# A change to a kernel

A Trainium2 kernel in raw Bass. Each change is traced through the code before it is run; then its result is given, and at the end why.

## The inputs

The reference program's inputs, by name, type and shape:

~~~text
x: float32 [3125, 256]
src: int32 [53125]
dst: int32 [53125]
edge_attr_3: float32 [53125, 3]
L0_gnn_W: float32 [256, 256]
L0_gnn_a_src: float32 [8, 32]
L0_gnn_a_dst: float32 [8, 32]
L0_gnn_edge_W: float32 [256, 3]
L0_gnn_edge_b: float32 [256]
L0_gnn_bias: float32 [256]
L1_gnn_W1l: float32 [256, 256]
L1_gnn_b1l: float32 [256]
L1_gnn_W1r: float32 [256, 256]
L1_gnn_W2l: float32 [256, 256]
L1_gnn_b2l: float32 [256]
L1_gnn_W2r: float32 [256, 256]
L1_gnn_W3l: float32 [256, 256]
L1_gnn_b3l: float32 [256]
L1_gnn_W3r: float32 [256, 256]
L2_gnn_W: float32 [256, 256]
L2_gnn_b: float32 [256]
L3_gnn_W0: float32 [256, 256]
L3_gnn_al0: float32 [4, 64]
L3_gnn_ar0: float32 [4, 64]
L3_gnn_b0: float32 [256]
L3_gnn_W1: float32 [256, 256]
L3_gnn_al1: float32 [4, 64]
L3_gnn_ar1: float32 [4, 64]
L3_gnn_b1: float32 [256]
~~~

## The kernel

This version passes the check below. Parts that the changes do not touch are left out, as marked.

~~~python
import concourse.bass as bass
from concourse import mybir
from contextlib import ExitStack
F32 = mybir.dt.float32
I32 = mybir.dt.int32
BF16 = mybir.dt.bfloat16
ALU = mybir.AluOpType
ACT = mybir.ActivationFunctionType
AX = mybir.AxisListType
N, E, D = 3125, 53125, 256
P = 128
FC = D // P
TILES = -(-E // P)
TILES += -TILES % 32
PAD_E = TILES * P
NPAD = -(-N // (5 * P)) * 5 * P
CW = 4 * P
CHUNKS = [(0, P)] + [(lo, CW) for lo in range(P, NPAD, CW)]
NCH = len(CHUNKS)
ROW_OF = [lo // P for lo, _ in CHUNKS]
ROWS = NPAD // P
WIDE = NPAD + P
BIG = 1.0e30
EPS = 1e-5
TW = D + 16
T = 8
NG = TILES // T
SLOTS = T + 1
LAYERS = [("gat_edge", 8, D + 16), ("sum", 0, D), ("sum", 0, D), ("sum", 0, D), ("sum", 0, D),
          ("gat", 4, D + 8), ("gat", 4, D + 8)]
NL = len(LAYERS)
ATT = [l for l in range(NL) if LAYERS[l][0] != "sum"]
LN_STAGES = [0, 3, 4, 6]
ROOT_STAGES = [0, 1, 2, 3]
# ... lines 35 to 44 stand in the diff
HEAD = D // 8 + 1
ASIDE = 16 * (4 + 3 * 4)
SUM_BUFS = 4
ROW_BUFS = [SUM_BUFS] * NL
PENS = 3 * P + 1
TQ = TILES // 4
PARTS = 3
# ... lines 52 to 55 left out
def gnn_program(nc, a, out, stop):
    last_stage = NL - 1 if stop is None else stop
    ctx = ExitStack()
    with ctx:
        def sb(name, shape, dt=F32):
            return ctx.enter_context(nc.sbuf_tensor(name, shape, dt))
        def sem(name):
            return ctx.enter_context(nc.semaphore(name))
        xT = sb("xT", [P, FC, NPAD])
        rT = sb("rT", [P, FC, NPAD])
        acc = sb("acc", [P, FC, WIDE])
        den = sb("den", [9, WIDE])
        inv = sb("inv", [9, 2, CW])
# ... lines 69 to 71 left out
        norm = sb("norm", [P, NPAD])
        w_table = [sb(f"w_table{s}", [P, FC, TW if s in (0, 5, 6) else D]) for s in range(NL)]
# ... lines 74 to 78 left out
        iota = sb("iota", [P, T * P])
        rank = sb("rank", [P, 1])
        ident16 = sb("ident16", [P, P], BF16)
        mean_w = sb("mean_w", [P, P])
# ... lines 83 to 86 left out
        head_col = {8: sb("head_col8", [P, FC, 8]), 4: sb("head_col4", [P, FC, 4])}
        deg_row = sb("deg_row", [9, P])
# ... lines 89 to 91 left out
        last = sb("last", [1, NG], I32)
        windows = sb("windows", [1, NG], I32)
        local = sb("local", [P, TILES])
        tile_at = sb("tile_at", [TQ, 4], I32)
        rows = sb("rows", [P, 4 * T * TW])
# ... lines 97 to 99 left out
        split = sb("split", [P, 2, 4, 4 * PARTS], BF16)
# ... lines 101 to 127 left out
        sum_hot = attr_all[:, :].rearrange("p (b t n) -> p b t n", b=2, t=T)
# ... lines 129 to 136 left out
        carry_row = sb("carry_row", [1, 2 * (8 * SLOTS + 1)])
        carry_th = sb("carry_th", [1, 2, 64])
# ... lines 139 to 156 stand in the diff
        sum_ps = [[ps[:, 2 + 2 * b + f, 0:P] for f in range(FC)] for b in range(2)]
        sums_ps = [ps[:, 2 + 2 * b:4 + 2 * b, 0:P] for b in range(2)]
# ... lines 159 to 174 left out
        tables = [nc.dram_tensor(f"table{l}", (NPAD, LAYERS[l][2]), F32, kind="Internal").ap() for l in range(NL)]
        scores = {l: nc.dram_tensor(f"scores{l}", (NPAD, 4 * PARTS), BF16, kind="Internal").ap() for l in (5, 6)}
# ... lines 177 to 181 left out
        loaded = sem("loaded")
        consts = sem("consts")
        built = sem("built")
# ... lines 185 to 201 left out
        split_ready = sem("split_ready")
# ... lines 203 to 208 left out
        tile_ready = sem("tile_ready")
# ... lines 210 to 234 left out
        inv_ready = sem("inv_ready")
        den_bc = sem("den_bc")
        v_ready = sem("v_ready")
        mean_ready = sem("mean_ready")
        c_ready = sem("c_ready")
# ... lines 240 to 242 left out
        rstd_ready = sem("rstd_ready")
        std_ready = sem("std_ready")
        to_act = sem("to_act")
        from_act = sem("from_act")
        st_ready = sem("st_ready")
        root_ready = sem("root_ready")
        root_held = sem("root_held")
        deg_held = sem("deg_held")
        mean_held = sem("mean_held")
# ... lines 252 to 262 stand in the diff
            def enter(self, i, per):
                self.i, self.per, self.k = i, per, 0
# ... lines 265 to 272 left out
            def wait(self, at):
                self.eng.wait_ge(self.s, at)
# ... lines 275 to 280 left out
        def wait_alone(eng, s, value):
            eng.wait_ge(s, value)
            eng.sem_inc(passed, 1)
        def pair_loop(eng, step):
            for par in range(2):
                step(par, 0, par)
            with eng.Fori(1, NG // 2 - 1) as i:
                for par in range(2):
                    step(2 * i + par, i, par)
            for par in range(2):
                step(NG - 2 + par, NG // 2 - 1, par)
# ... lines 292 to 307 left out
        def row_banks(i, s, last):
            nk = CHUNKS[i][1] // P
            if s in ROOT_STAGES and not last:
                return [(6 + k // 2, range(k, min(k + 2, nk))) for k in range(0, nk, 2)]
            return [(4 + k, range(k, k + 1)) for k in range(nk)]
        def further_windows(eng, g, body):
            n = eng.value_load(windows[0:1, bass.ds(g, 1)], min_val=1, max_val=T)
            with eng.If(n > 1):
# ... lines 316 to 339 stand in the diff
            return rows[:, at:at + T * W].rearrange("p (t w) -> p t w", t=T)
        def rows_landed(eng, l, par, h):
            eng.wait_ge(src_landed[par], LANDED_BEFORE[l][par] + (h + 1) * 16 * T)
        def gat_loop(eng, step, chain=None, per=0):
# ... lines 344 to 365 left out
        def edge_pe(pe, l, turns, sum_turns):
            mm = nc.tensor.matmul
# ... lines 368 to 492 left out
        def sum_pe(pe, l, turns, sum_turns):
            mm = nc.tensor.matmul
            pe.wait_ge(row_out, ROWS * (l + 1))
            mean = l in MEAN_LAYERS
# ... lines 497 to 506 left out
                return ins
# ... lines 508 to 514 stand in the diff
                node_sums_of(par).then_inc(node_ready, 1)
# ... lines 516 to 528 left out
        def gat_pe(pe, l, turns, sum_turns):
            mm = nc.tensor.matmul
# ... lines 531 to 628 left out
        def node_pe(pe, s):
            mm = nc.tensor.matmul
            cb, rb = NCH * (s + 1), ROWS * (s + 1)
            last = s == last_stage
# ... lines 633 to 637 left out
            if s in LN_STAGES:
                lb = NCH * LN_STAGES.index(s)
            def source(i):
                lo, n = CHUNKS[i]
# ... lines 642 to 674 stand in the diff
                pe.wait_ge(sq_ready, lb + i + 1)
                if i > 0:
                    pe.wait_ge(st_ready, NCH * s + i)
                for k in range(n // P):
                    for f in range(FC):
                        ins = mm(ps[:, 2, k:k + 1], t[i % 2][:, f, k * P:(k + 1) * P], mean_w[:, 0:1],
                                 start=f == 0, stop=f == 1)
                ins.then_inc(var_ready, 1)
# ... lines 683 to 689 stand in the diff
                    pe.wait_ge(root_held, NCH * ROOT_STAGES.index(s) + i)
                wr = w_root[s + 1] if s < 3 else w_table[4]
                x = source(i)
                for f in range(FC):
# ... lines 694 to 704 stand in the diff
                        ins = table_row(x, k, ps[:, b, (k - held[0]) * D:(k - held[0]) * D + w])
                    ins.then_inc(row_ready, len(held))
            def table_row(x, k, into):
# ... lines 708 to 710 left out
                else:
                    for f in range(FC):
# ... lines 713 to 747 stand in the diff
            def hot(g, par, half):
                if half == 0:
                    if isinstance(g, int) and g == 0:
                        act.wait_ge(consts, CONSTS)
# ... lines 752 to 761 left out
            def encoded(m, q):
                at = 4 * m + q
                act.wait_ge(enc_ready, at + 1)
                if not (isinstance(at, int) and at < 2):
                    act.wait_ge(prod_ready, at - 1)
# ... lines 767 to 855 left out
        def sum_act(act, l):
            def step(g, h, par):
                act.wait_ge(windows_done, NG * l + g - 1)
                wait_alone(act, node_ready, NG * l + g + 1)
                if l == MEAN_LAYERS[0]:
                    nc.scalar.activation(mean_of[:, bass.ds(g, 1)], ps[:, 0, par:par + 1], ACT.Copy).then_inc(mean_held, 1)
# ... lines 862 to 865 left out
        def node_act(act, s):
            cb, rb = NCH * (s + 1), ROWS * (s + 1)
            last = s == last_stage
            w = D if last else LAYERS[s + 1][2]
            if s in LN_STAGES:
                lb = NCH * LN_STAGES.index(s)
            if s in FROM_ACT_STAGES:
                fb = NCH * FROM_ACT_STAGES.index(s)
# ... lines 874 to 902 stand in the diff
                    for f in range(FC):
                        if s < 3:
                            ins = nc.scalar.activation(acc[:, f, lo:lo + n], ps[:, 4 + f, 0:n], ACT.Identity,
                                                       bias=bias[:, s + 1, f:f + 1])
# ... lines 907 to 935 stand in the diff
            TH = T * H
# ... lines 937 to 939 left out
            def turned_hots(x, j, h):
                par, turn = pair_of(j, h)
                dve.wait_ge(high_landed[par], 16 * (turn + 1))
                V.tensor_scalar(edge_turned[:, par, :, :].rearrange("p t e -> p (t e)"), high_row[:, par, :], rank[:, 0:1],
                                None, ALU.is_equal).then_inc(edge_turned_ready, 1)
            def products(m, q):
                at = 4 * m + q
                dve.wait_ge(enc_copied, at + 1)
                dve.wait_ge(h_ready, at + 1)
                V.tensor_tensor(prod[:, q % 2, :, :], enc[:, q % 2, :, :], h_ps[:, :, H:TW], ALU.mult).then_inc(prod_ready, 1)
# ... lines 950 to 1094 left out
        def sum_dve(dve, l, turns, sum_turns):
            V = nc.vector
            node_reg = dve.alloc_register(f"node{l}")
            def make_onehot(g, k, w, par):
                return V.tensor_scalar(sum_hot[:, par % 2, k, :], iota[:, 0:P] if w is None else iota[:, bass.ds(w * P, P)],
                                       local[:, bass.ds(g * T + k, 1)], None, ALU.is_equal)
# ... lines 1101 to 1103 left out
            def add_group(g, par):
# ... lines 1105 to 1128 left out
                dve.sem_inc(windows_done, 1)
                dve.sem_inc(rows_free, 1)
            def hot_group(g, par):
# ... lines 1132 to 1145 stand in the diff
            V = nc.vector
            H = 4
# ... lines 1148 to 1152 left out
            def turned_hots(n, j, h):
                par, turn = pair_of(j, h)
                tables_landed(dve, l, par, turn)
                V.tensor_scalar(turned_hot[:, par, :, :].rearrange("p t e -> p (t e)"), high_row[:, par, :], rank[:, 0:1],
                                None, ALU.is_equal).then_inc(turned_hot_ready, 1)
            def edge_scores(n, b, h):
# ... lines 1159 to 1161 left out
                V.scalar_tensor_tensor(al3[:, 0:TH], al[:, 0:TH], 0.2, al[:, 0:TH], ALU.mult, ALU.max).then_inc(al_ready, 1)
# ... lines 1163 to 1262 left out
            ch.flat()
            gat_loop(dve, step, ch, GAT_STEPS)
# ... lines 1265 to 1271 stand in the diff
            if s in LN_STAGES:
                lb = NCH * LN_STAGES.index(s)
            if s in FROM_ACT_STAGES:
                fb = NCH * FROM_ACT_STAGES.index(s)
            def both(x):
                return x.unsqueeze(1).broadcast_to([P, FC, x.shape[-1]])
            def reciprocals(i):
                if s not in ATT or i >= NCH:
# ... lines 1280 to 1288 stand in the diff
                    dve.wait_ge(st_ready, NCH * s + i - 1)
                if s in DEN_STAGES:
                    dve.wait_ge(den_bc, NCH * DEN_STAGES.index(s) + i + 1)
                if s in ATT:
                    ch.then(V.tensor_tensor(x, acc[:, :, lo:lo + n], ps[:, 0:FC, 0:n], ALU.mult))
                    for f in range(FC):
                        ins = V.scalar_tensor_tensor(x[:, f, :], x[:, f, :], bias[:, s, f:f + 1],
                                                     (rT if s == 6 else xT)[:, f, lo:lo + n], ALU.add, ALU.add)
                    if s == 0:
                        ins.then_inc(v_ready, 1)
                    else:
# ... lines 1300 to 1306 stand in the diff
            def elu(i, into):
                n = CHUNKS[i][1]
                return V.scalar_tensor_tensor(into, t[i % 2][:, :, 0:n], -1.0, u[i % 2][:, :, 0:n], ALU.add, ALU.max)
            def residual(i):
                if s not in (4, 6):
                    return
                lo, n = CHUNKS[i]
                x, r = u[i % 2][:, :, 0:n], xT[:, :, lo:lo + n]
                dve.wait_ge(from_act, fb + i + 1)
                if s == 6:
                    ch.then(elu(i, x))
                V.tensor_tensor(x, t[i % 2][:, :, 0:n] if s == 4 else x, r, ALU.add).then_inc(v_ready, 1)
            def centred(i):
# ... lines 1320 to 1332 stand in the diff
            def normed(i):
                lo, n = CHUNKS[i]
                x = xT[:, :, lo:lo + n]
# ... lines 1336 to 1373 stand in the diff
                    if i >= 4:
                        dve.wait_ge(row_ready, rb + ROW_OF[i - 3])
                    V.tensor_scalar((u + t)[i % 4][:, :, 0:n], acc[:, :, lo:lo + n], 0.0, None, ALU.max).then_inc(st_ready, 1)
# ... lines 1377 to 1383 left out
        def _(sp):
            n_loads = [0]
# ... lines 1386 to 1392 stand in the diff
            load(last[:, :], a["last_row"])
# ... lines 1394 to 1411 stand in the diff
            sp.dma_start(pen_rows.rearrange("(p j) w -> p j w", j=4), pens_of_tile).then_inc(aside, 16)
            for j in range(2):
                sp.dma_start(pen_ends[j:j + 1, :].rearrange("o (p k) -> (o p) k", k=4), ends_of_tile[:, j, :]).then_inc(aside, 16)
            for k in range(PARTS):
                for j in range(PARTS):
                    at = 4 * (PARTS * k + j)
                    sp.dma_start(attr_parts[at:at + 4, :].rearrange("c (b n) -> (c b) n", n=ATTR), attr_part[:, k, :]).then_inc(aside, 16)
                sp.dma_start(w_edge_parts[k], w_edge_part[:, k, :]).then_inc(aside, 16)
            sp.wait_ge(aside, ASIDE)
            sp.dma_start(w_enc[:, :], w_edge_parts.rearrange("k c d -> (k c) d").unsqueeze(0).broadcast_to([PARTS, PARTS * 4, D])
                         ).then_inc(aside, 16)
            def high_of(x, par):
                sp.dma_start(high_row[:, par, :], in_tiles[bass.ds(x, 1), :].partition_broadcast(P)).then_inc(high_landed[par], 16)
            def edge_tables(x, h, par):
# ... lines 1426 to 1444 left out
                for j in range(2):
                    at = (2 * par + j) * 8 * SLOTS
# ... lines 1447 to 1449 left out
            for l in ATT:
# ... lines 1451 to 1453 left out
                def seg(g, h, par, l=l, H=H):
                    sp.wait_ge(seg_free, NG * ATT.index(l) + g + 1)
                    sp.dma_start(pens[0:T * H, par, :],
                                 pen_rows[bass.ds(g * T, T), :].unsqueeze(1).broadcast_to([T, H, PENS])).then_inc(seg_landed[par], 16)
                    for j in range(2):
                        at = (2 * par + j) * H * SLOTS
                        sp.dma_start(gat_pen_row[0:1, at:at + H * SLOTS].rearrange("o (h s) -> o h s", h=H)[:, :, 1 - j:SLOTS - j],
                                     pen_ends[j:j + 1, bass.ds(g * T, T)].unsqueeze(1)
                                     .broadcast_to([1, H, T])).then_inc(seg_landed[par], 16)
                    sp.dma_start(high_row[:, par, :], in_tiles[bass.ds(g, 1), :].partition_broadcast(P)).then_inc(seg_landed[par], 16)
# ... lines 1464 to 1474 stand in the diff
            one_left.then(nc.gpsimd.memset(ident[:, :], 0.0))
            one_left.then(nc.gpsimd.affine_select(out=ident[:, :], in_=ident[:, :], compare_op=ALU.not_equal, fill=1.0,
# ... lines 1477 to 1487 left out
            for H in (8, 4):
                band(head_of[H][:, :, :], [[P, FC], [1, P]], 0, -(D // H), D // H)
                band(head_col[H][:, :, :], [[P, FC], [-(D // H), H]], 0, 1, D // H)
# ... lines 1491 to 1504 stand in the diff
                    splitting.then(nc.gpsimd.tensor_copy(to[:, :, 4:8], rest[:, 0, :, :]))
                    splitting.then(nc.gpsimd.tensor_tensor(rest[:, 1, :, :], rest[:, 0, :, :], to[:, :, 4:8], ALU.subtract))
                    nc.gpsimd.tensor_copy(to[:, :, 8:12], rest[:, 1, :, :]).then_inc(split_ready, 1)
            for l in range(n_edge_layers):
# ... lines 1509 to 1515 stand in the diff
                            near_of_tile[:, j, :], None, scores[l].rearrange("n (w o) -> (n w) o", o=1),
                            bass.IndirectOffsetOnAxis(ap=tile_at[:, j:j + 1], axis=0)).then_inc(near_gathered, 16)
                for g in range(NG):
# ... lines 1519 to 1523 left out
                    for k in range(T):
                        pool.indirect_dma_start(
                            src_rows(l, par)[:, k, :], None, tables[l][:, :],
                            bass.IndirectOffsetOnAxis(ap=src_idx[:, g * T + k:g * T + k + 1], axis=0)
                            ).then_inc(src_landed[par], 16)
# ... lines 1529 to 1554 stand in the diff
                elif LAYERS[l][0] == "gat":
# ... lines 1556 to 1560 left out
        def _(dve):
            V = nc.vector
            ch = Steps(dve, dve_step)
            dve.sem_inc(added, 1)
            V.memset(mean_w[:, :], 1.0 / D)
            V.memset(eps[:, :], EPS)
            V.memset(unit[:, :], 1.0)
# ... lines 1568 to 1575 stand in the diff
            ch.then(V.tensor_tensor(windows[:, :], last[:, :], base[0:1, :], ALU.subtract))
            ch.then(V.tensor_scalar(windows[:, :], windows[:, :], 7, None, ALU.arith_shift_right))
            ch.then(V.tensor_scalar(windows[:, :], windows[:, :], 1.0, None, ALU.add))
# ... lines 1579 to 1600 left out
            V.tensor_scalar(ends_of_tile, ends_of_tile, -BIG, None, ALU.mult)
            ch.then(V.tensor_scalar(pens_of_tile, pens_of_tile, -BIG, None, ALU.mult))
            for j in range(2):
# ... lines 1604 to 1625 stand in the diff
            V.memset(acc[:, :, :], 0.0)
            for l in range(n_edge_layers):
                dve.wait_ge(row_out, ROWS * (l + 1))
# ... lines 1629 to 1640 left out
def lay_out(x, src, dst, edge_attr_3, **w):
# ... lines 1642 to 1653 left out
    seg = np.stack([dst_p[t * P:t * P + P + 2] for t in range(TILES)])
# ... lines 1655 to 1689 left out
~~~

## The check

Each version is built for the chip and then run in the instruction-level simulator with its race detector on. The run must end, and the outputs must be finite and agree with the reference within bounds. A version can fail by a data race, a semaphore race, a deadlock, NaN or inf, wrong values, a read of memory that it has not written, or a refusal by the build. The simulator fills memory that was never written with NaN and refuses most reads of bytes that still belong to an earlier tile.

## Change 1, to the kernel above

~~~diff
--- before.py
+++ after.py
@@ -35,10 +35,12 @@
 MEAN_LAYERS = [1, 2, 3]
 DEN_STAGES = [0, 3, 5, 6]
 FROM_ACT_STAGES = [3, 4, 5, 6]
-LOADS = 27
+LOADS = 18
 LOADED = 16 * LOADS
 CONSTS = 4 + 3 * 5
-TABLE_SEM = [16 * NCH * (s + max(0, s - 5)) for s in range(NL + 1)]
+STORES = [[0, 0]]
+for _c in range(NCH * (NL + 1)):
+    STORES.append([v + (32 if _c // NCH in (5, 6) else 16) * (b == _c % 2) for b, v in enumerate(STORES[-1])])
 SEG_BEFORE = {0: 0, 5: 24 * NG, 6: 56 * NG}
 SEG_LOADS = {0: 48, 5: 64, 6: 64}
 ATTR = 4 * PAD_E // P
@@ -139,18 +141,22 @@
         rescale = sb("rescale", [8, 1])
         resc_f = [sb(f"resc_f{p}", [P, FC]) for p in range(2)]
         resc_h = [sb(f"resc_h{p}", [8, 1]) for p in range(2)]
-        part = [rows[:, i * FC * CW:(i + 1) * FC * CW].rearrange("p (f n) -> p f n", f=FC) for i in range(5)]
-        u, t = [part[0], part[2]], [part[1], part[3]]
-        diag = [part[4][:, 0, :], part[4][:, 1, :]]
+        part = [rows[:, i * FC * CW:(i + 1) * FC * CW].rearrange("p (f n) -> p f n", f=FC) for i in range(4)]
+        u, t = [part[0], part[1]], [part[2], part[3]]
         st = part[3]
+        diag = rows[:, 4 * FC * CW:4 * FC * CW + CW]
+        scaled_at = 4 * FC * CW + CW + 2 * 4 * D
+        scaled = [rows[:, scaled_at + b * FC * CW:scaled_at + (b + 1) * FC * CW].rearrange("p (f n) -> p f n", f=FC) for b in range(2)]
         inv_row = den[0:1, :]
+        def tb(w, b):
+            at = 4 * FC * CW + CW + b * 4 * w
+            return rows[:, at:at + 4 * w].rearrange("p (k w) -> p k w", k=4)
         dst_by_group = rT[0:NG, 0, 0:T * P].bitcast(I32)
         in_tile = rT[0:NG, 0, T * P:T * P + T * P // 2].bitcast(BF16)
         first_of_tile = rT[0:NG, 0, 2 * T * P + 16:2 * T * P + 24].bitcast(I32)
         seg_of_tile = rT[0:TQ, 1, 0:4 * (P + 2)].bitcast(I32).rearrange("p (j w) -> p j w", j=4)
         ends_of_tile = rT[0:TQ, 0, 2 * T * P:2 * T * P + 8].rearrange("p (j k) -> p j k", j=2)
         pens_of_tile = rT[0:TQ, 1, 640:640 + 4 * PENS].rearrange("p (j w) -> p j w", j=4)
-        tb = [rows[:, 5 * FC * CW + b * 4 * TW:5 * FC * CW + (b + 1) * 4 * TW].rearrange("p (k w) -> p k w", k=4) for b in range(2)]
         ps = ctx.enter_context(nc.psum_tensor("ps", [P, 8, 512], F32))
         h_ps = ps[:, 0:2, 0:TW]
         enc_ps = ps[:, 4, 0:2 * D].rearrange("p (t d) -> p t d", t=2)
@@ -252,11 +258,11 @@
         inverse_ready = sem("inverse_ready")
         row_ready = sem("row_ready")
         row_out = sem("row_out")
-        table_written = sem("table_written")
-        tb_free = sem("tb_free")
+        stored = [sem("stored0"), sem("stored1")]
         passed = sem("passed")
         built_pe = sem("built_pe")
-        out_written = sem("out_written")
+        score_loaded = [sem("score_loaded0"), sem("score_loaded1")]
+        x_loaded = [sem(f"x_loaded{i}") for i in range(NCH)]
         class Steps:
             def __init__(self, eng, s):
                 self.eng, self.s, self.base, self.k, self.i, self.per = eng, s, 0, 0, 0, 0
@@ -316,24 +322,32 @@
                 with eng.Fori(1, n) as w:
                     body(w)
             eng.end_ifs()
+        def tables_stored(eng, c):
+            if c >= 0:
+                eng.wait_ge(stored[c % 2], STORES[c + 1][c % 2])
         def store_tables(sp, s):
             last = s == last_stage
+            def inverse_out(i):
+                if s == 0 and i < NCH:
+                    lo, n = CHUNKS[i]
+                    sp.wait_ge(inv_ready, i + 1)
+                    sp.dma_start(inv_row[:, lo:lo + n], inv[8:9, i % 2, 0:n]).then_inc(deg_held, 16)
+            inverse_out(0)
+            inverse_out(1)
             for i, (lo, n) in enumerate(CHUNKS):
                 nk, b = n // P, (NCH * (s + 1) + i) % 2
+                inverse_out(i + 2)
                 sp.wait_ge(row_out, ROWS * (s + 1) + lo // P + nk)
-                if last:
-                    sp.dma_start(out[lo:lo + n, :].rearrange("(k p) w -> p k w", p=P), tb[b][:, 0:nk, 0:D]).then_inc(out_written, 16)
-                    sp.wait_ge(out_written, 16 * i + 16)
-                else:
-                    w = LAYERS[s + 1][2]
-                    sp.dma_start(tables[s + 1][lo:lo + n, :].rearrange("(k p) w -> p k w", p=P),
-                                 tb[b][:, 0:nk, 0:w]).then_inc(table_written, 16)
-                    if s + 1 in scores:
-                        sp.wait_ge(split_ready, NCH * (s - 4) + i + 1)
-                        sp.dma_start(scores[s + 1][lo:lo + n, :].rearrange("(k p) w -> p k w", p=P),
-                                     split[:, b, 0:nk, :]).then_inc(table_written, 16)
-                    sp.wait_ge(table_written, TABLE_SEM[s + 1] + (TABLE_SEM[s + 2] - TABLE_SEM[s + 1]) // NCH * (i + 1))
-                sp.sem_inc(tb_free, 1)
+                w = D if last else LAYERS[s + 1][2]
+                to = out if last else tables[s + 1]
+                sp.dma_start(to[lo:lo + n, :].rearrange("(k p) w -> p k w", p=P), tb(w, b)[:, 0:nk, :]).then_inc(stored[b], 16)
+                if not last and s + 1 in scores:
+                    sp.wait_ge(split_ready, NCH * (s - 4) + i + 1)
+                    sp.dma_start(scores[s + 1][lo:lo + n, :].rearrange("(k p) w -> p k w", p=P),
+                                 split[:, b, 0:nk, :]).then_inc(stored[b], 16)
+            if last:
+                for c in (NCH * (s + 2) - 2, NCH * (s + 2) - 1):
+                    tables_stored(sp, c)
         def src_rows(l, par):
             kind, _, W = LAYERS[l]
             at = par * T * (W if kind == "sum" else TW)
@@ -508,7 +522,7 @@
             def sum_group(g, h, par):
                 rows_landed(pe, l, par, h)
                 pe.wait_ge(windows_done, NG * l + g - 1)
-                pe.wait_ge(tile_ready, TILES * (l - 1) + (g + 1) * T)
+                pe.wait_ge(tile_ready, NG * (l - 1) + g + 1)
                 if l == MEAN_LAYERS[0]:
                     pe.wait_ge(inverse_ready, g + 1)
                     turned_inverse(ps[:, 0, par:par + 1], inverse_row[par % 2])
@@ -642,33 +656,29 @@
                 if s in (1, 2):
                     return (u + t)[i % 4][:, :, 0:n]
                 if s == 3 and not last:
-                    return t[i % 2][:, :, 0:n]
+                    return scaled[i % 2][:, :, 0:n]
                 return (rT if s == 5 else xT)[:, :, lo:lo + n]
             def factors(i):
+                if s not in DEN_STAGES or i >= NCH:
+                    return
                 lo, n = CHUNKS[i]
-                if s in ATT:
+                if i > 0 and s == 0:
+                    pe.wait_ge(v_ready, lb + i)
+                elif i > 0:
+                    pe.wait_ge(to_act, NCH * FROM_ACT_STAGES.index(s) + i)
+                if s == 3:
+                    ins = mm(ps[:, 0, 0:n], deg_row[:, :], den[0:9, lo:lo + n], start=True, stop=True)
+                else:
                     H = LAYERS[s][1]
                     pe.wait_ge(inv_ready, NCH * ATT.index(s) + i + 1)
-                    if i > 0 and s in LN_STAGES:
-                        pe.wait_ge(c_ready, lb + i)
-                    elif i > 0:
-                        pe.wait_ge(to_act, NCH * FROM_ACT_STAGES.index(s) + i)
                     for f in range(FC):
                         ins = mm(ps[:, f, 0:n], head_of[H][:, f, :], inv[0:H, i % 2, 0:n], start=True, stop=True)
-                if s == 0:
-                    if i > 0:
-                        pe.wait_ge(deg_held, i)
-                    ins = mm(ps[:, 3, 0:n], deg_row[:, :], inv[:, i % 2, 0:n], start=True, stop=True)
-                if s == 3:
-                    if i > 0:
-                        pe.wait_ge(to_act, NCH * FROM_ACT_STAGES.index(s) + i)
-                    ins = mm(ps[:, 3, 0:n], deg_row[:, :], den[0:9, lo:lo + n], start=True, stop=True)
                 ins.then_inc(den_bc, 1)
             def mean(i):
                 n = CHUNKS[i][1]
                 pe.wait_ge(v_ready, lb + i + 1)
                 for f in range(FC):
-                    ins = mm(ps[:, 0, 0:n], mean_w[:, :], u[i % 2][:, f, 0:n], start=f == 0, stop=f == 1)
+                    ins = mm(ps[:, 3, 0:n], mean_w[:, :], u[i % 2][:, f, 0:n], start=f == 0, stop=f == 1)
                 ins.then_inc(mean_ready, 1)
             def variance(i):
                 n = CHUNKS[i][1]
@@ -683,7 +693,7 @@
             def spread_rstd(i):
                 n = CHUNKS[i][1]
                 pe.wait_ge(diag_ready, lb + i + 1)
-                mm(ps[:, 2, 0:n], mean_w[:, :], diag[i % 2][:, 0:n], start=True, stop=True).then_inc(rstd_ready, 1)
+                mm(ps[:, 2, 0:n], mean_w[:, :], diag[:, 0:n], start=True, stop=True).then_inc(rstd_ready, 1)
             def roots(i):
                 n = CHUNKS[i][1]
                 if i > 0:
@@ -694,11 +704,9 @@
                     for k in range(FC):
                         ins = mm(ps[:, 4 + f, 0:n], wr[:, k, f * P:(f + 1) * P], x[:, k, :], start=k == 0, stop=k == 1)
                 ins.then_inc(root_ready, 1)
-            def table_rows(i, ks):
+            def table_rows(i):
                 x = source(i)
                 for b, held in row_banks(i, s, last):
-                    if held[0] not in ks:
-                        continue
                     if i > 0:
                         pe.wait_ge(row_out, rb + min(ROW_OF[i], ROW_OF[i - 1] + held[-1] + 1))
                     for k in held:
@@ -713,35 +721,31 @@
                         ins = mm(into, x[:, f, k * P:(k + 1) * P], w_table[s + 1][:, f, 0:w],
                                  start=f == 0, stop=f == 1)
                 return ins
+            factors(0)
             if s in LN_STAGES:
                 for x in range(NCH + 2):
-                    if x < NCH and s in DEN_STAGES:
-                        factors(x)
                     if 0 <= x - 1 < NCH:
                         variance(x - 1)
+                    factors(x + 1)
+                    if x < NCH:
+                        mean(x)
+                    if 0 <= x - 1 < NCH:
+                        spread_rstd(x - 1)
                     if x >= 2:
                         pe.wait_ge(st_ready, NCH * s + x - 1)
                         if root:
                             roots(x - 2)
-                    if x < NCH:
-                        mean(x)
-                    if x >= 2:
-                        table_rows(x - 2, (0, 1))
-                    if 0 <= x - 1 < NCH:
-                        spread_rstd(x - 1)
-                    if x >= 2:
-                        table_rows(x - 2, (2, 3))
+                        table_rows(x - 2)
             else:
-                if s == 5:
-                    factors(0)
                 for i in range(NCH):
-                    if s == 5 and i + 1 < NCH:
-                        factors(i + 1)
+                    factors(i + 1)
                     if s >= 0:
                         pe.wait_ge(st_ready, NCH * s + i + 1)
+                    else:
+                        pe.wait_ge(x_loaded[i], 16)
                     if root:
                         roots(i)
-                    table_rows(i, range(4))
+                    table_rows(i)
         def edge_act(act, l):
             H = 8
             TH = T * H
@@ -874,29 +878,25 @@
             def squares(i):
                 n = CHUNKS[i][1]
                 act.wait_ge(c_ready, lb + i + 1)
-                if s == 3 and i > 1:
-                    act.wait_ge(row_ready, rb + ROW_OF[i - 1])
                 nc.scalar.activation(t[i % 2][:, :, 0:n], u[i % 2][:, :, 0:n], ACT.Square).then_inc(sq_ready, 1)
             def stds(i):
                 nk = CHUNKS[i][1] // P
                 act.wait_ge(var_ready, lb + i + 1)
                 nc.scalar.activation(std[:, i % 2, 0:nk], ps[:, 2, 0:nk], ACT.Sqrt, bias=eps[:, :]).then_inc(std_ready, 1)
             def middle(i):
+                if s not in FROM_ACT_STAGES or i >= NCH:
+                    return
                 lo, n = CHUNKS[i]
-                if s == 0:
-                    act.wait_ge(den_bc, i + 1)
-                    nc.scalar.activation(inv_row[:, lo:lo + n], ps[0:1, 3, 0:n], ACT.Copy).then_inc(deg_held, 1)
-                if s in FROM_ACT_STAGES:
-                    act.wait_ge(to_act, fb + i + 1)
+                act.wait_ge(to_act, fb + i + 1)
                 if s == 3:
-                    nc.scalar.activation(norm[:, lo:lo + n], norm[:, lo:lo + n], ACT.Sqrt).then_inc(from_act, 1)
+                    ins = nc.scalar.activation(norm[:, lo:lo + n], norm[:, lo:lo + n], ACT.Sqrt)
                 if s == 4:
                     for f in range(FC):
                         ins = nc.scalar.activation(t[i % 2][:, f, 0:n], u[i % 2][:, f, 0:n], ACT.Relu, bias=bias[:, 4, f:f + 1])
-                    ins.then_inc(from_act, 1)
                 if s in (5, 6):
-                    nc.scalar.activation(t[i % 2][:, :, 0:n], t[i % 2][:, :, 0:n], ACT.Exp).then_inc(from_act, 1)
-            def outward(i):
+                    ins = nc.scalar.activation(t[i % 2][:, :, 0:n], t[i % 2][:, :, 0:n], ACT.Exp)
+                ins.then_inc(from_act, 1)
+            def roots_out(i):
                 lo, n = CHUNKS[i]
                 if s in ROOT_STAGES and not last:
                     act.wait_ge(root_ready, NCH * ROOT_STAGES.index(s) + i + 1)
@@ -907,29 +907,35 @@
                         else:
                             ins = nc.scalar.activation(acc[:, f, lo:lo + n], ps[:, 4 + f, 0:n], ACT.Copy)
                     ins.then_inc(root_held, 1)
-                act.wait_ge(tb_free, cb + i + 1)
-                for b, held in row_banks(i, s, last):
+            def rows_out(i, half):
+                banks = row_banks(i, s, last)
+                cut = (len(banks) + 1) // 2
+                if half == 0:
+                    tables_stored(act, cb + i - 2)
+                for b, held in banks[:cut] if half == 0 else banks[cut:]:
                     act.wait_ge(row_ready, rb + ROW_OF[i] + held[-1] + 1)
-                    nc.scalar.activation(tb[(cb + i) % 2][:, held[0]:held[-1] + 1, 0:w],
+                    nc.scalar.activation(tb(w, (cb + i) % 2)[:, held[0]:held[-1] + 1, :],
                                          ps[:, b, 0:len(held) * w].rearrange("p (k w) -> p k w", k=len(held)),
                                          ACT.Copy).then_inc(row_out, len(held))
+            middle(0)
             if s in LN_STAGES:
                 for x in range(NCH + 2):
                     if 0 <= x - 1 < NCH:
-                        squares(x - 1)
+                        stds(x - 1)
                     if x < NCH:
-                        middle(x)
-                    if 0 <= x - 1 < NCH:
-                        stds(x - 1)
+                        squares(x)
                     if x >= 2:
-                        outward(x - 2)
+                        roots_out(x - 2)
+                        rows_out(x - 2, 0)
+                    middle(x + 1)
+                    if x >= 2:
+                        rows_out(x - 2, 1)
             else:
-                if s == 5:
-                    middle(0)
                 for i in range(NCH):
-                    if s == 5 and i + 1 < NCH:
-                        middle(i + 1)
-                    outward(i)
+                    roots_out(i)
+                    rows_out(i, 0)
+                    middle(i + 1)
+                    rows_out(i, 1)
         def edge_dve(dve, l, ch, turns, sum_turns):
             V = nc.vector
             H = 8
@@ -1132,14 +1138,14 @@
                 if l == MEAN_LAYERS[0]:
                     node = V.value_load(base[0:1, bass.ds(g, 1)], min_val=0, max_val=N)
                     V.tensor_copy(inverse_row[par % 2], inv_row[:, bass.ds(node, P)]).then_inc(inverse_ready, 1)
-                for k in range(T):
-                    make_onehot(g, k, None, par).then_inc(tile_ready, 1)
+                V.tensor_tensor(sum_hot[:, par % 2, :, :], iota[:, 0:P].unsqueeze(1).broadcast_to([P, T, P]),
+                                local[:, bass.ds(g * T, T)].unsqueeze(2).broadcast_to([P, T, P]), ALU.is_equal).then_inc(tile_ready, 1)
             def step(g, h, par):
                 if not is_last(g):
                     hot_group(g + 1, par + 1)
                 add_group(g, par)
             if l in MEAN_LAYERS:
-                dve.wait_ge(deg_held, NCH)
+                dve.wait_ge(deg_held, 16 * NCH)
             hot_group(0, 0)
             sum_loop(dve, step)
         def gat_dve(dve, l, ch, turns, sum_turns):
@@ -1265,7 +1271,7 @@
             add_group(NG - 1, 1)
         def node_dve(dve, s, ch):
             V = nc.vector
-            cb, rb = NCH * (s + 1), ROWS * (s + 1)
+            rb = ROWS * (s + 1)
             last = s == last_stage
             dve.wait_ge(added, NG * (s + 1) + 1)
             rows_of = slice(0, 9 if s == 0 else LAYERS[s][1])
@@ -1280,9 +1286,13 @@
                     return
                 lo, n = CHUNKS[i]
                 x = inv[rows_of, i % 2, 0:n]
+                if s == 0 and i > 1:
+                    dve.wait_ge(deg_held, 16 * (i - 1))
                 ch.then(V.tensor_scalar(x, den[rows_of, lo:lo + n], floor[rows_of, :] if s == 0 else 1e-30, None, ALU.max))
                 V.reciprocal(x, x).then_inc(inv_ready, 1)
             def inputs(i):
+                if i >= NCH:
+                    return
                 lo, n = CHUNKS[i]
                 x = u[i % 2][:, :, 0:n]
                 if i > 1:
@@ -1300,7 +1310,7 @@
                         ch.then(ins)
                         V.tensor_scalar(t[i % 2][:, :, 0:n], x, 0.0, None, ALU.min).then_inc(to_act, 1)
                 elif s == 3:
-                    V.tensor_scalar(norm[:, lo:lo + n], ps[:, 3, 0:n], 1.0, None, ALU.add).then_inc(to_act, 1)
+                    V.tensor_scalar(norm[:, lo:lo + n], ps[:, 0, 0:n], 1.0, None, ALU.add).then_inc(to_act, 1)
                     V.tensor_tensor(x, acc[:, :, lo:lo + n], xT[:, :, lo:lo + n], ALU.add).then_inc(v_ready, 1)
                 else:
                     V.tensor_tensor(x, acc[:, :, lo:lo + n], both(norm[:, lo:lo + n]), ALU.mult).then_inc(to_act, 1)
@@ -1320,13 +1330,13 @@
                 n = CHUNKS[i][1]
                 x = u[i % 2][:, :, 0:n]
                 dve.wait_ge(mean_ready, lb + i + 1)
-                V.tensor_tensor(x, x, both(ps[:, 0, 0:n]), ALU.subtract).then_inc(c_ready, 1)
+                V.tensor_tensor(x, x, both(ps[:, 3, 0:n]), ALU.subtract).then_inc(c_ready, 1)
             def diagonals(i):
                 n = CHUNKS[i][1]
                 nk = n // P
                 dve.wait_ge(std_ready, lb + i + 1)
                 ch.then(V.reciprocal(std[:, i % 2, 4:4 + nk], std[:, i % 2, 0:nk]))
-                V.scalar_tensor_tensor(diag[i % 2][:, 0:n].rearrange("p (k n) -> p k n", k=nk),
+                V.scalar_tensor_tensor(diag[:, 0:n].rearrange("p (k n) -> p k n", k=nk),
                                        ident[:, :].unsqueeze(1).broadcast_to([P, nk, P]), float(D),
                                        std[:, i % 2, 4:4 + nk].unsqueeze(2).broadcast_to([P, nk, P]),
                                        ALU.mult, ALU.mult).then_inc(diag_ready, 1)
@@ -1336,38 +1346,39 @@
                 dve.wait_ge(rstd_ready, lb + i + 1)
                 ins = V.tensor_tensor(x, u[i % 2][:, :, 0:n], both(ps[:, 2, 0:n]), ALU.mult)
                 if s == 3 and not last:
+                    if i > 1:
+                        dve.wait_ge(row_ready, rb + ROW_OF[i - 1])
                     ch.then(ins)
-                    ins = V.tensor_tensor(t[i % 2][:, :, 0:n], x, both(norm[:, lo:lo + n]), ALU.mult)
+                    ins = V.tensor_tensor(scaled[i % 2][:, :, 0:n], x, both(norm[:, lo:lo + n]), ALU.mult)
                 ins.then_inc(st_ready, 1)
             def inverse_root(i):
                 if s == 3:
                     lo, n = CHUNKS[i]
                     dve.wait_ge(from_act, fb + i + 1)
                     ch.then(V.reciprocal(norm[:, lo:lo + n], norm[:, lo:lo + n]))
-            if s in ATT:
+            if s in ATT + [3, 4]:
                 reciprocals(0)
+                inputs(0)
                 reciprocals(1)
             if s in LN_STAGES:
                 for x in range(NCH + 1):
                     if x < NCH:
-                        inputs(x)
+                        residual(x)
                     if x >= 1:
                         diagonals(x - 1)
                     if x < NCH:
-                        residual(x)
                         centred(x)
                     if x >= 1:
                         normed(x - 1)
+                    inputs(x + 1)
                     if x < NCH:
                         inverse_root(x)
-                        reciprocals(x + 2)
+                    reciprocals(x + 2)
             elif s == 5:
-                inputs(0)
                 for i, (lo, n) in enumerate(CHUNKS):
-                    if i + 1 < NCH:
-                        inputs(i + 1)
                     dve.wait_ge(from_act, fb + i + 1)
                     elu(i, rT[:, :, lo:lo + n]).then_inc(st_ready, 1)
+                    inputs(i + 1)
                     reciprocals(i + 2)
             else:
                 for i, (lo, n) in enumerate(CHUNKS):
@@ -1386,7 +1397,15 @@
             def load(dst, src):
                 n_loads[0] += 1
                 sp.dma_start(dst, src).then_inc(loaded, 16)
-            load(xT[:, :, :], a["xT"].rearrange("(f p) n -> p f n", p=P))
+            for n, s in enumerate((0, 5, 6)):
+                sp.dma_start(part[n][:, :, 0:D], a[f"w_out{s}"].rearrange("(k p) i -> p k i", p=P)).then_inc(score_loaded[min(n, 1)], 16)
+                sp.dma_start(part[n][:, 0, D:D + 4], a[f"score_cols{s}"]).then_inc(score_loaded[min(n, 1)], 16)
+                if s == 0:
+                    for k in range(FC):
+                        sp.dma_start(w_table[0][:, k, 8:TW].rearrange("p (h d) -> p h d", h=8)[:, :, 1:HEAD],
+                                     a["w_table0"][k * P:(k + 1) * P, :].rearrange("p (h d) -> p h d", h=8)).then_inc(score_loaded[0], 16)
+            for i, (lo, n) in enumerate(CHUNKS):
+                sp.dma_start(xT[:, :, lo:lo + n], a["xT"][:, lo:lo + n].rearrange("(f p) n -> p f n", p=P)).then_inc(x_loaded[i], 16)
             load(src_idx[:, :], a["src_idx"])
             load(dst_idx[:, :], a["dst_idx"])
             load(base[:, :], a["base_row"].partition_broadcast(P))
@@ -1394,18 +1413,12 @@
             load(dst_by_group, a["dst_groups"])
             load(seg_of_tile, a["dst_seg"].rearrange("(p j) w -> p j w", j=4))
             load(bias[:, :, :], a["biases"].rearrange("p (l f) -> p l f", f=FC))
-            for k in range(FC):
-                load(w_table[0][:, k, 8:TW].rearrange("p (h d) -> p h d", h=8)[:, :, 1:HEAD],
-                     a["w_table0"][k * P:(k + 1) * P, :].rearrange("p (h d) -> p h d", h=8))
             for s in range(1, NL):
                 load(w_table[s][:, :, 0:D], a[f"w_table{s}"].rearrange("(k p) o -> p k o", p=P))
             for s in w_root:
                 load(w_root[s], a[f"w_root{s}"].rearrange("(k p) o -> p k o", p=P))
             load(w_edge_rest, a["w_edge"])
             load(attr_rest, a["attrT"].rearrange("c (b n) -> (c b) n", n=ATTR))
-            for n, s in enumerate((0, 5, 6)):
-                load(part[n][:, :, 0:D], a[f"w_out{s}"].rearrange("(k p) i -> p k i", p=P))
-                load(part[n][:, 0, D:D + 4], a[f"score_cols{s}"])
             assert n_loads[0] * 16 == LOADED, n_loads
             sp.wait_ge(tables_ready, 1)
             sp.dma_start(in_tiles[:, :], in_tile).then_inc(aside, 16)
@@ -1464,11 +1477,17 @@
                 if l == 0:
                     store_tables(sp, -1)
                     pair_loop(sp, edge_tables)
-                    for s in range(0, min(4, last_stage) + 1):
+                    for s in range(0, min(3, last_stage) + 1):
                         store_tables(sp, s)
                 else:
-                    pair_loop(sp, seg)
-                    store_tables(sp, l)
+                    seg(0, 0, 0)
+                    seg(1, 0, 1)
+                    store_tables(sp, l - 1)
+                    with sp.Fori(1, NG // 2) as i:
+                        for par in range(2):
+                            seg(2 * i + par, i, par)
+            if last_stage >= 4:
+                store_tables(sp, last_stage)
         @block.gpsimd
         def _(pool):
             one_left = Steps(pool, consts)
@@ -1491,14 +1510,13 @@
             band(deg_row[:, :], [[0, P]], -8, 1, 1)
             assert one_left.k == CONSTS
             pool.sem_inc(seg_free, 2)
-            pool.sem_inc(tb_free, 2)
             pool.wait_ge(loaded, LOADED)
             splitting = Steps(pool, split_step)
             def split_scores(l):
                 for i, (lo, n) in enumerate(CHUNKS):
                     nk, b = n // P, (NCH * l + i) % 2
                     wait_alone(pool, row_out, ROWS * l + lo // P + nk)
-                    er = tb[b][:, 0:nk, D + 4:D + 8]
+                    er = tb(D + 8, b)[:, 0:nk, D + 4:D + 8]
                     to, rest = split[:, b, 0:nk, :], left[:, :, 0:nk, :]
                     splitting.then(nc.gpsimd.tensor_copy(to[:, :, 0:4], er))
                     splitting.then(nc.gpsimd.tensor_tensor(rest[:, 0, :, :], er, to[:, :, 0:4], ALU.subtract))
@@ -1509,7 +1527,8 @@
                 kind = LAYERS[l][0]
                 if kind == "gat":
                     split_scores(l)
-                pool.wait_ge(table_written, TABLE_SEM[l + 1])
+                for c in (NCH * (l + 1) - 2, NCH * (l + 1) - 1):
+                    tables_stored(pool, c)
                 if kind == "gat":
                     for j in range(4):
                         pool.indirect_dma_start(
@@ -1529,26 +1548,35 @@
         @block.tensor
         def _(pe):
             mm = nc.tensor.matmul
-            pe.wait_ge(loaded, LOADED)
             pe.wait_ge(consts, CONSTS)
+            def score_weights(n, cols, m):
+                for k in range(FC):
+                    ins = mm(ps[:, m, 0:cols] if n == 0 else ps[:, 1 + n, m * cols:(m + 1) * cols],
+                             part[n][:, k, m * P:(m + 1) * P], st[:, k, n * 16:n * 16 + cols], start=k == 0, stop=k == 1)
+                return ins
+            pe.wait_ge(score_loaded[0], 64)
             pe.wait_ge(built, 1)
-            for n, (s, cols) in enumerate(((0, 16), (5, 8), (6, 8))):
+            for m in range(FC):
+                ins = score_weights(0, 16, m)
+            ins.then_inc(built_pe, 1)
+            pe.wait_ge(score_loaded[1], 64)
+            pe.wait_ge(built, 2)
+            for n in (1, 2):
                 for m in range(FC):
-                    for k in range(FC):
-                        ins = mm(ps[:, 3 * m + n, 0:cols], part[n][:, k, m * P:(m + 1) * P],
-                                 st[:, k, n * 16:n * 16 + cols], start=k == 0, stop=k == 1)
+                    ins = score_weights(n, 8, m)
             ins.then_inc(built_pe, 1)
-            pe.wait_ge(built, 2)
+            pe.wait_ge(built, 3)
             turns, sum_turns = Turns(pe, "pe_turns"), Turns(pe, "pe_sum_turns")
             node_pe(pe, -1)
+            pe.wait_ge(loaded, LOADED)
+            pe.wait_ge(built, 4)
             for l in range(n_edge_layers):
                 {"gat": gat_pe, "sum": sum_pe, "gat_edge": edge_pe}[LAYERS[l][0]](pe, l, turns, sum_turns)
                 node_pe(pe, l)
         @block.scalar
         def _(act):
+            node_act(act, -1)
             act.wait_ge(loaded, LOADED)
-            act.wait_ge(built, 2)
-            node_act(act, -1)
             for l in range(n_edge_layers):
                 if LAYERS[l][0] == "gat_edge":
                     edge_act(act, l)
@@ -1568,8 +1596,29 @@
             V.memset(one[:, :], 1.0)
             V.memset(den[:, :], 0.0)
             V.memset(st[:, :, 0:48], 0.0)
+            dve.wait_ge(consts, CONSTS)
+            def score_columns(n, H):
+                for j in range(2):
+                    for k in range(FC):
+                        ins = V.tensor_scalar(st[:, k, 16 * n + j * H:16 * n + (j + 1) * H], head_col[H][:, k, :],
+                                              part[n][:, 0, D + 2 * j + k:D + 2 * j + k + 1], None, ALU.mult)
+                return ins
+            dve.wait_ge(score_loaded[0], 64)
+            score_columns(0, 8).then_inc(built, 1)
+            dve.wait_ge(score_loaded[1], 64)
+            score_columns(1, 4)
+            score_columns(2, 4).then_inc(built, 1)
+            dve.wait_ge(built_pe, 1)
+            for m in range(FC):
+                V.tensor_copy(w_table[0][:, m, 0:8], ps[:, m, 0:8])
+                ins = V.tensor_copy(w_table[0][:, m, 8:TW].rearrange("p (h d) -> p h d", h=8)[:, :, 0:1], ps[:, m, 8:16].unsqueeze(2))
+            ins.then_inc(built, 1)
             dve.wait_ge(loaded, LOADED)
-            dve.wait_ge(consts, CONSTS)
+            dve.wait_ge(built_pe, 2)
+            for n in (1, 2):
+                for m in range(FC):
+                    ins = V.tensor_copy(w_table[4 + n][:, m, D:D + 8], ps[:, 1 + n, 8 * m:8 * m + 8])
+            ins.then_inc(built, 1)
             V.tensor_scalar(floor[:, :], deg_row[:, 0:1], 1e-10, None, ALU.max)
             by_group = lambda x: x[:, :].rearrange("p (g t) -> p g t", t=T)
             V.tensor_tensor(by_group(local), by_group(dst_idx), base[:, :].unsqueeze(2).broadcast_to([P, NG, T]), ALU.subtract)
@@ -1604,22 +1653,6 @@
                 ch.then(V.tensor_copy(perm[0:32, j, :, 1 - j:SLOTS - j], ident[0:32, 0:32].rearrange("p (t h) -> p h t", t=T)))
                 ch.then(V.tensor_copy(edge_perm[0:64, j, :, 1 - j:SLOTS - j], ident[0:64, 0:64].rearrange("p (t h) -> p h t", t=T)))
             dve.sem_inc(tables_ready, 1)
-            for n, H in enumerate((8, 4, 4)):
-                for j in range(2):
-                    for k in range(FC):
-                        ins = V.tensor_scalar(st[:, k, 16 * n + j * H:16 * n + (j + 1) * H], head_col[H][:, k, :],
-                                              part[n][:, 0, D + 2 * j + k:D + 2 * j + k + 1], None, ALU.mult)
-            ins.then_inc(built, 1)
-            dve.wait_ge(built_pe, 1)
-            for n, (s, cols) in enumerate(((0, 16), (5, 8), (6, 8))):
-                for m in range(FC):
-                    if s == 0:
-                        V.tensor_copy(w_table[0][:, m, 0:8], ps[:, 3 * m, 0:8])
-                        ins = V.tensor_copy(w_table[0][:, m, 8:TW].rearrange("p (h d) -> p h d", h=8)[:, :, 0:1],
-                                            ps[:, 3 * m, 8:16].unsqueeze(2))
-                    else:
-                        ins = V.tensor_copy(w_table[s][:, m, D:D + cols], ps[:, 3 * m + n, 0:cols])
-            ins.then_inc(built, 1)
             turns, sum_turns = Turns(dve, "dve_turns"), Turns(dve, "dve_sum_turns")
             ch.flat()
             dve.wait_ge(aside, ASIDE)
~~~

### Trace

1. Hunks in order:
- Constants: `LOADS` 27 to 18; `TABLE_SEM` replaced by `STORES`.
- Buffers in `rows`: four `part` blocks, one `diag`, `tb(w, b)`, two `scaled` blocks.
- Semaphores: `table_written`, `tb_free`, `out_written` go; `stored[2]`, `score_loaded[2]`, `x_loaded[NCH]` come.
- `store_tables`: no wait after each store; `inverse_out` copies `inv[8:9]` to `inv_row` by DMA on `deg_held`.
- `sum_pe`/`sum_dve`: `tile_ready` once per group, one broadcast `tensor_tensor`; `deg_held` wait becomes `16 * NCH`.
- `node_pe`: `factors` one chunk ahead, banks 0 and 1 (bank 0 in stage 3); mean in bank 3; `table_rows` unsplit.
- `node_act`: `stds` before `squares`, `middle(x + 1)`, rows in two halves.
- `node_dve`: `inputs(x + 1)` ahead; a `deg_held` wait in `reciprocals`; a `row_ready` wait for `scaled`.
- SP: early score and x loads; two `seg` loads before `store_tables(l - 1)`.
- Pool: waits on `stored`. PE, ACT and DVE start: stage -1 runs before `loaded`.

2. Constants. N = 3125 gives NPAD 3200, chunks of 128 and six of 512, so NCH = 7 and ROWS = 25. TILES = 416, NG = 52. The old 27 loads lose `xT` (1), `w_table[0]` (2) and the score pieces (6): 18 remain. `score_loaded[0]` receives two part loads plus two `w_table[0]` loads, 64; `score_loaded[1]` receives four, 64. Both waits are for the complete total.

3. Space in `rows`: 4*8*272 = 8704 floats. `part` ends at 4096 and `diag` at 4608. `tb(272, 1)` ends at 6784; `tb(256, 1)` ends at 6656. `scaled_at` is 4608 + 2048 = 6656, and two blocks end at 8704. Does `scaled` hit `tb`? It is used only with `s == 3 and not last`, where w = 256 and `tb` ends at 6656. No overlap.

4. Set-up. DVE waits `consts` and `score_loaded[0]`, writes `st`, and raises `built` to 1; PE multiplies into banks 0 and 1 and raises `built_pe`. It then uses banks 2 and 3 and raises `built_pe` to 2. Starting the m = 1 group in bank 2 clears only bits; the Trainium skill's PSUM page says data stays, and the m = 0 group is already complete. DVE copies banks 0 and 1 into `w_table[0]`, `built` = 3, before `node_pe(pe, -1)`. That stage uses banks 4 to 7, away from banks 2 and 3, which DVE reads later. `pe.wait_ge(x_loaded[i], 16)` covers each chunk of `xT`.

5. Stores. Chunk c uses `stored[c % 2]`. Can chunk c+2 be in flight beside chunk c on one semaphore? The store of c+2 waits for `row_out` from ACT, which first runs `tables_stored(act, cb + i - 2)`, the full total through c. No. Stages 4 and 5 have c // NCH equal to 5 and 6 and two DMAs each, matching 32. The `split` half is protected by the same wait. For layer l the pool waits on c = 7l+5 and 7l+6, the last of each parity. Stage 6 ends on c = 54 and 55, both waited by SP.

6. `seg(0)` and `seg(1)` for l = 5 need `seg_free` 53 and 54. The pool gives 2; the releases in layer 0 are in left-out lines. `Fori(1, NG // 2)` then covers groups 2 to 51. The order of stores is -1, 0..3, 4 in l = 5, 5 in l = 6, then 6: each once.

7. Node banks. Bank 3 mean: PE at x = 1 runs `variance(0)` first, waiting `sq_ready`, which follows `c_ready` 1, so `centred(0)` has read bank 3 before `mean(1)`. Banks 0 and 1: `factors(i)` waits `v_ready` or `to_act` i, after DVE read them. `diag` is single: `normed(i)` waits `rstd_ready` before `diagonals(i + 1)`. `t` is reused after `var_ready`, which ACT waits in `stds`.

8. Deadlock in stage 0? `reciprocals(5)` at DVE x = 3 needs `deg_held` 64. The DMA for chunk 3 is issued at SP i = 1, after `row_out` for chunk 0. ACT finishes chunk 0 at x = 2, needing `c_ready` 3 and `st_ready` 1, both from DVE at x ≤ 2. No cycle. In stage 6, `residual(x)` needs `middle(x)`, issued by ACT at x - 1, which needs `inputs(x)` by DVE at x - 1. That also advances.

9. `deg_held` by hand. SP runs `inverse_out(0)` after `inv_ready` 1 and `inverse_out(1)` after `inv_ready` 2, each with `.then_inc(deg_held, 16)` on the one semaphore. DVE runs `reciprocals(0)`, `inputs(0)`, `reciprocals(1)`. The new guard is `if s == 0 and i > 1`, so `reciprocals(1)` waits for no DMA. At x = 0, `reciprocals(2)` runs `dve.wait_ge(deg_held, 16)` and overwrites `inv[:, 0]`, which DMA 0 reads. Is DMA 0 finished before DMA 1 is issued? SP waits only on `inv_ready` between them, and DVE raises that without looking at `deg_held`. So both DMAs can be in flight at the wait for 16.

10. Does queue order rescue it? Both are SP DMAs. The Trainium skill's DMA page says completion is not FIFO per issuing engine, and that two DMAs in flight sharing one semaphore can satisfy a wait with the later one's early increments. HWDGE also posts 16 − k at once for a DMA on k engines. So 16 may be a mixture from DMAs 0 and 1. Could another wait order DMA 0 earlier? `den_bc` covers PE's read of `inv`, not SP's. Nothing orders it.

11. Later trips repeat it. At i = 3 the wait is 32 while DMA 2 may be in flight; at i = 6 it is 80 with DMAs 4 and 5 possible. The final `16 * NCH` = 112 is complete and safe. A consequence of an early pass is DVE overwriting `inv[8:9, 0]` while DMA 0 reads it, a secondary data race.

12. Remaining places. `inv_row` overwrites den row 0 only after `inv_ready`, when DVE has read that chunk; stage 3 multiplies row 0 by zero in `deg_row` and reads row 8. `tile_ready` has one increment per group and its wait is `NG * (l - 1) + g + 1`: consistent. The broadcast `tensor_tensor` takes two SBUF inputs both starting at partition 0.

13. Ranking: the wait on `deg_held` of step 9 is present on every schedule as an ambiguous threshold, first met in stage 0. No earlier fault appeared in set-up or stage -1. The forecast is a semaphore race on `deg_held`, with the data race on `inv` as its possible effect.

Verdict before the run: it fails with a semaphore race (chance of passing: 17 in 100).

### Result

The version failed with a data race.

~~~text
RaceCondition: Single-core race (core 0)
WRITE(rows) without proper synchronization with prior op WRITE(rows) which is DVE instruction #6, but this WRITE is only synchronized with DVE instructions through #0.
Prior Instruction I-26124 : DVE Memset out=[dt.float32@rows_set+3072:[[8704, 128], [512, 2], [1, 48]]] mode=Const constant=0 
Current Instruction I-26127 : DVE TensorScalarPtr wait:S[score_loaded0]>=64 out=[dt.float32@rows_set+3072:[[8704, 128], [1, 8]]] in=[dt.float32@head_col8_set:[[16, 128], [1, 8]], dt.float32@rows_set+256:[[8704, 128], [1, 1]]] op0=AluOpType.mult reverse0=False op1=AluOpType.bypass reverse1=False apply_transpose=False is_tensor_scalar_addr=False is_scalar_tensor_tensor=False is_tensor_tensor_scan=False negate_second_output=False 
~~~

## Trying a fix

The message sets memset DVE #6, `V.memset(st[:, :, 0:48], 0.0)`, against a TensorScalarPtr ordered behind DVE only through #0. Both start at `rows` float 3072, where `st` = `part[3]` begins. Change 1 moved `score_columns` straight behind the memset; its waits, `consts` and `score_loaded[0]`, come from Pool and DMA, and the intervening `ch.then` steps are gone. The memset needs its own completion wait: `ch.then`.
Same slip: the old `built` 2 followed DVE's tables. ACT dropped it, and `built` 4 now precedes `local` and `perm`. Left-out readers likely need that order; `tables_ready` gives it.
Separately, step 9 found `deg_held` ambiguous: DMAs 0 and 1 may both fly at the wait for 16. SP must wait `16 * i` before DMA i, keeping later increments behind counted ones.

~~~diff
--- before.py
+++ after.py
@@ -332,4 +332,6 @@
                     lo, n = CHUNKS[i]
                     sp.wait_ge(inv_ready, i + 1)
+                    if i > 0:
+                        sp.wait_ge(deg_held, 16 * i)
                     sp.dma_start(inv_row[:, lo:lo + n], inv[8:9, i % 2, 0:n]).then_inc(deg_held, 16)
             inverse_out(0)
@@ -1571,4 +1573,5 @@
             pe.wait_ge(loaded, LOADED)
             pe.wait_ge(built, 4)
+            pe.wait_ge(tables_ready, 1)
             for l in range(n_edge_layers):
                 {"gat": gat_pe, "sum": sum_pe, "gat_edge": edge_pe}[LAYERS[l][0]](pe, l, turns, sum_turns)
@@ -1578,4 +1581,5 @@
             node_act(act, -1)
             act.wait_ge(loaded, LOADED)
+            act.wait_ge(tables_ready, 1)
             for l in range(n_edge_layers):
                 if LAYERS[l][0] == "gat_edge":
@@ -1596,5 +1600,5 @@
             V.memset(one[:, :], 1.0)
             V.memset(den[:, :], 0.0)
-            V.memset(st[:, :, 0:48], 0.0)
+            ch.then(V.memset(st[:, :, 0:48], 0.0))
             dve.wait_ge(consts, CONSTS)
             def score_columns(n, H):
~~~

The wait behind the memset puts every `st` write after it. SP's new wait needs only DMAs already issued, so it adds no cycle. `tables_ready` rises once in the printed lines, after DVE set-up that needs nothing from ACT or PE beyond `built_pe` 2. `ch.then` adds one count to `dve_step`, which later steps likely follow. The first fault stopped the run early, so a further race in the reordered node stages may still show. Chance of passing: 62 in 100.

The patched version passed the check.

The run confirms that the patched version passes, though it was not run on a chip. The message shows that the memset needs a wait; no run tested a hunk alone, so no run shows the need for the other three. `ch.then` on the memset cures the fault. The `tables_ready` waits guess at left-out readers; SP's wait gives up the overlap of each inverse DMA with the next.

## Why change 1 failed

The deciding rule comes from the message: two overlapping DVE writes need a completion wait or an explicit drain between them, and program order alone does not count. Before the change, `ch.then(...)` steps stood between the memset and the score writes; likely their waits ordered it, for the body of `Steps.then` is not printed.

The Trainium skill's VectorE page reports stale reads on trn2 where a DVE op reads what the DVE op just before it wrote, with no semaphore between them. The message here reports a write after a write, and this kernel was not run on a chip, so no run shows what it would do there.

The trace in hindsight. Step 4 fell short at "DVE waits `consts` and `score_loaded[0]`, writes `st`", which is what the code does but leaves a hazard unchecked. It passed over the memset, printed as context directly above the added `dve.wait_ge(consts, CONSTS)`, and checked only the handoffs between engines and the PSUM banks. Listing who raises those two semaphores would have shown that neither covers DVE's earlier write. Step 13's "No earlier fault appeared in set-up" falls with it.

The `deg_held` finding of steps 9 to 11 is sound by the DMA page, but its failure was not run, because the set-up fault comes first. The patched version closes it: with SP's wait for `16 * i`, DMA 1 starts only after DMA 0 has raised its full 16, so an increment that DVE's wait does not count comes after those that it does.

To carry over. When a block is moved up on DVE, find for each buffer it reads or writes the earlier write by DVE itself and the wait or explicit drain that shows that write complete. Waits on DMA or on another engine's work do not count unless they follow from it.
